# A change to a kernel

A Trainium2 kernel in raw Bass. Each change is traced through the code before it is run; then its result is given, and at the end why.

## The inputs

From the reference program:

~~~python
kernel_name = 'mk_xattn_ffn_d4_seqx_r4_9b000d'
~~~

The reference program's inputs, by name, type and shape:

~~~text
x: float32 [4, 512, 256]
ctx_1024: float32 [4, 512, 256]
fside_BxSxS2_0: float32 [4, 512, 512]
mask_1x1xSxS2_ik0: int32 [1, 1, 512, 512]
mask_1x1xSxS2_ic1: int32 [1, 1, 512, 512]
L0_xattn_wq: float32 [256, 256]
L0_xattn_bq: float32 [256]
L0_xattn_wk: float32 [256, 256]
L0_xattn_bk: float32 [256]
L0_xattn_wv: float32 [256, 256]
L0_xattn_bv: float32 [256]
L0_xattn_wo: float32 [256, 256]
L0_xattn_bo: float32 [256]
L0_ffn_gate_w: float32 [16, 256]
L0_ffn_w1: float32 [16, 256, 1024]
L0_ffn_w2: float32 [16, 1024, 256]
L1_xattn_w_q: float32 [256, 1024]
L1_xattn_b_q: float32 [1024]
L1_xattn_w_k: float32 [256, 1024]
L1_xattn_b_k: float32 [1024]
L1_xattn_w_v: float32 [256, 1024]
L1_xattn_b_v: float32 [1024]
L1_xattn_w_o: float32 [1024, 256]
L1_xattn_b_o: float32 [256]
L1_xattn_ln_g: float32 [256]
L1_xattn_ln_b: float32 [256]
L1_ffn_gate_w: float32 [32, 256]
L1_ffn_gate_b: float32 [32]
L1_ffn_w1: float32 [32, 257, 1024]
L1_ffn_w2: float32 [32, 1025, 256]
L2_xattn_Wq: float32 [256, 256]
L2_xattn_Wkv: float32 [512, 256]
L2_xattn_Wo: float32 [256, 256]
L2_ffn_gate_w: float32 [256, 8]
L2_ffn_bias: float32 [8]
L2_ffn_up_w: float32 [8, 256, 1024]
L2_ffn_up_b: float32 [8, 1024]
L2_ffn_down_w: float32 [8, 1024, 256]
L2_ffn_down_b: float32 [8, 256]
L2_ffn_sw_up: float32 [256, 1024]
L2_ffn_sb_up: float32 [1024]
L2_ffn_sw_down: float32 [1024, 256]
L2_ffn_sb_down: float32 [256]
L3_xattn_Wk: float32 [256, 256]
L3_xattn_bk: float32 [256]
L3_xattn_Wv: float32 [256, 256]
L3_xattn_bv: float32 [256]
L3_xattn_Wo: float32 [256, 256]
L3_xattn_bo: float32 [256]
L3_xattn_gammas: float32 [16, 1, 1]
L3_ffn_U1: float32 [256, 64]
L3_ffn_V1: float32 [64, 1024]
L3_ffn_b1: float32 [1024]
L3_ffn_U2: float32 [1024, 64]
L3_ffn_V2: float32 [64, 256]
L3_ffn_b2: float32 [256]
~~~

## The kernel

This version passes the check below. Parts that the changes do not touch are left out, as marked.

~~~python
from contextlib import ExitStack
import numpy as np
import concourse.bass as bass
from concourse import mybir
F32 = mybir.dt.float32
BF16 = mybir.dt.bfloat16
I32 = mybir.dt.int32
U32 = mybir.dt.uint32
ALU = mybir.AluOpType
ACT = mybir.ActivationFunctionType
AX = mybir.AxisListType
ds = bass.ds
P = 128
B, S, D = 4, 512, 256
N = B * S
NT = N // P
TB = S // P
KD = D // P
# ... lines 19 to 23 left out
        self.nc, self.dram, self.ctx = nc, dram, ctx
# ... lines 25 to 33 left out
    def sb(self, ctx, name, shape, dt):
        return ctx.enter_context(self.nc.sbuf_tensor(name, shape, dt))
    def ps(self, ctx, name, shape, dt):
        return ctx.enter_context(self.nc.psum_tensor(name, shape, dt))
    def sem(self, name):
        self.layer_sems.append(self.nc.alloc_semaphore(name=name))
        return self.layer_sems[-1]
# ... lines 41 to 48 left out
            def _(pool):
                for first, end in zip(starts, ends):
                    pool.sem_clear(range(first, end))
# ... lines 52 to 57 left out
    nc, dram = c.nc, c.dram
# ... lines 59 to 61 left out
        def _(sp):
            x = dram["x"].rearrange("(t p) d -> p t d", p=P)
            for n in range(B):
                sp.dma_start(c.x[:, n * TB:(n + 1) * TB, :], x[:, n * TB:(n + 1) * TB, :]).then_inc(x_loaded[n], 16)
            sp.dma_start(c.ident[:], dram["ident"]).then_inc(c.resident_loaded, 16)
            sp.dma_start(c.ctxT[:], dram["ctxT"].rearrange("(k p) t -> p k t", p=P)).then_inc(c.resident_loaded, 16)
        @block.vector
        def _(dve):
            nc.vector.memset(c.ones_row[:], 1.0)
            nc.vector.memset(c.ones_pp[:], 1.0)
            for t in range(NT):
                if t % TB == 0:
                    dve.wait_ge(x_loaded[t // TB], 16)
                nc.vector.bn_stats(c.stats[:, t, :], c.x[:, t, :])
            dve.wait_ge(c.resident_loaded, 32)
            nc.vector.tensor_copy(c.identb[:], c.ident[:])
# ... lines 78 to 80 left out
def layer_norm(c, owner, tag, loads=None, prepare=None):
    nc = c.nc
    c.xn = c.sb(owner, tag + "x_normed", [P, NT, D], F32)
    c.xnT = c.sb(owner, tag + "x_normed_T", [P, KD, N], F32)
    stats = c.stats
    with ExitStack() as ctx:
# ... lines 87 to 89 left out
        chain = c.sem(tag + "ln_chain")
# ... lines 91 to 97 left out
                def _(sp):
                    loads(sp)
# ... lines 100 to 121 left out
            def _(act):
                act.wait_ge(chain, 3)
                nc.scalar.activation(std[:], var[:], ACT.Sqrt).then_inc(std_done, 1)
                with act.Fori(0, NT // 2) as j:
                    act.wait_ge(turned, j + 1)
                    nc.scalar.copy(c.xnT[:, :, ds(j * 2 * P, 2 * P)],
                                   tp[:, ds(j % 2, 1), :].rearrange("p o (k t) -> p (o k) t", k=KD)
                                   ).then_inc(turn_free, 1)
# ... lines 130 to 140 left out
def project_split(c, ctx, tag, jobs, weights_loaded, n_loads, dest, rope=None):
    nc = c.nc
    NJ = len(jobs)
    R = 4
# ... lines 145 to 227 left out
            def _(pool):
                with pool.Fori(0, B) as b:
                    for j in range(NJ):
                        n = b * NJ + (j + 1)
                        pool.wait_ge(mid_done, n)
                        nc.gpsimd.tensor_tensor(parts[:, j % R, 2, :], rest[:, j % R, :], parts[:, j % R, 1, :],
                                                ALU.subtract).then_inc(lo_done, 1)
            @block.sync
            def _(sp):
                with sp.Fori(0, B) as b:
                    for j, (_, _, _, _, _, d, r) in enumerate(jobs):
                        sp.wait_ge(lo_done, b * NJ + (j + 1))
                        to = dest[d][:, r * P:(r + 1) * P, ds(b * S, S)].rearrange("n p t -> p n t")
                        sp.dma_start(to, parts[:, j % R, :, :]).then_inc(stored[j % R], 16)
                for i in range(R):
                    sp.wait_ge(stored[i], 16 * (B * NJ // R + 1))
# ... lines 244 to 292 left out
def attention(c, tag, dk, qs, ks, vaug, o_dram, mask=None):
# ... lines 294 to 307 left out
    with ExitStack() as ctx:
# ... lines 309 to 328 left out
        o_done, o_read, rden_done = (c.sem(tag + n) for n in ("o_done", "o_read", "rden_done"))
# ... lines 330 to 342 left out
        with nc.Block() as block:
# ... lines 344 to 527 left out
            def _(act):
# ... lines 529 to 545 left out
                def turned_copy(u, i):
                    act.wait_ge(oT_done, u + 1)
                    wait_pos(act, o_done, u + (-1))
                    nc.scalar.copy(oT[0:VW, i % 2, :], op[0:VW, :]).then_inc(oT_copied, 1)
# ... lines 550 to 553 left out
def output_projection(c, tag, HD, o_dram, wo, bo, loads, weights_loaded, n_loads, ln=None, eps=1e-6):
    nc = c.nc
    KO = HD // P
    with ExitStack() as ctx:
# ... lines 558 to 562 left out
        turned, copied, summed, added = (c.sem(tag + n) for n in ("o_turned", "o_copied", "o_summed", "o_added"))
# ... lines 564 to 574 left out
        with nc.Block() as block:
            @block.sync
            def _(sp):
                for t in range(NT):
                    wait_pos(sp, turned, t - 3)
                    sp.dma_start(o[:, t % 4, :], o_dram[t * P:(t + 1) * P, :]).then_inc(o_loaded[t % 4], 16)
                    if t == 1:
                        loads(sp)
# ... lines 583 to 617 left out
            def _(dve):
# ... lines 619 to 630 left out
                else:
                    rdone = c.sem(tag + "post_r")
# ... lines 633 to 655 left out
def attention_layer(c, tag, dk, names, scale, mask=None, rope=False, ln=None):
    nc, dram = c.nc, c.dram
# ... lines 658 to 663 left out
    with ExitStack() as ctx:
        loaded = c.sem(tag + "w_loaded")
# ... lines 666 to 673 left out
        with ExitStack() as wctx:
# ... lines 675 to 694 left out
            def loads(sp):
# ... lines 696 to 728 left out
def project_out(c, tag, HD, o_dram, wo_n, bo_n, ln):
    nc, dram = c.nc, c.dram
    with ExitStack() as ctx:
# ... lines 732 to 736 left out
        def loads(sp):
            sp.dma_start(wo[:], dram[wo_n].rearrange("(k p) n -> p k n", p=P)).then_inc(out_loaded, 16)
            if bo_n:
                sp.dma_start(bo[:], dram[bo_n].partition_broadcast(P)).then_inc(out_loaded, 16)
            if ln:
                for t, name in zip(lnp, ln):
                    sp.dma_start(t[:], dram[name].partition_broadcast(P)).then_inc(out_loaded, 16)
# ... lines 744 to 752 left out
        ones_set, done, counted = (c.sem(tag + n) for n in ("ones_set", "sums_done", "counted"))
        with nc.Block() as block:
            @block.vector
            def _(dve):
                nc.vector.memset(onesf[:], 1.0).then_inc(ones_set, 1)
                nc.vector.tensor_reduce(count[:], mq[:], AX.X, ALU.max).then_inc(counted, 1)
                dve.wait_ge(counted, 1)
                nc.vector.tensor_scalar(am[:], count[:], 0.0, None, ALU.is_lt)
                dve.wait_ge(done, 1)
                nc.vector.tensor_copy(vsum[:].rearrange("p (b w) -> p b w", b=B), vs[:, :, 0:W])
            @block.tensor
            def _(pe):
                pe.wait_ge(ones_set, 1)
                for b in range(B):
                    for t in range(TB):
                        last = nc.tensor.matmul(vs[:, b, 0:W], onesf[:],
                                                vaug[:, b * TB + t, :, :].rearrange("p h d -> p (h d)"),
                                                start=(t == 0), stop=(t == TB - 1))
                last.then_inc(done, 1)
# ... lines 772 to 787 left out
def expert_blocks(c, tag, blocks, NB, disp, eout, w1, w2, gelu, biases=None, expert_of=None):
    nc = c.nc
    FT = 8
    F = FT * P
    tiles = [(r, min(P, NB - r)) for r in range(0, NB, P)]
    NTL = len(tiles)
    NW, M = 3, 6
    with ExitStack() as ctx:
# ... lines 796 to 808 left out
        turned, copied, h_done, g_done, o_done, o_copied = (
# ... lines 810 to 816 left out
        def there(u):
            return not isinstance(u, int) or 0 <= u < blocks
        with nc.Block() as block:
            @block.sync
            def _(sp):
                def load_rows(u, w):
                    wait_pos(sp, turned, u + (1 - NW))
                    for n, (r, m) in enumerate(tiles):
                        sp.dma_start(rows[0:m, w, n, :], disp[ds(u * NB + r, m), :]).then_inc(r_loaded[w], 16)
                def load_weights(u, w):
# ... lines 827 to 830 left out
                    wait_pos(sp, g_done, u * FT + (1 - NW) * FT)
                    sp.dma_start(w1s[:, w, :, :].rearrange("p k n -> p (k n)"), at(w1)).then_inc(w1_loaded[w], 16)
# ... lines 833 to 835 left out
                    sp.dma_start(w2s[:, w, :, :].rearrange("p k n -> p (k n)"), at(w2)).then_inc(w2_loaded[w], 16)
                    if biases:
                        row = biases[1][e] if isinstance(e, int) else biases[1][ds(e, 1)].rearrange("o n -> (o n)")
                        sp.dma_start(b2s[:, w, :], row.partition_broadcast(P)).then_inc(w2_loaded[w], 16)
# ... lines 840 to 855 left out
            def _(pe):
# ... lines 857 to 864 left out
                def up(u, i):
                    pe.wait_ge(w1_loaded[i % NW], (u // NW) * WL + WL)
                    pe.wait_ge(copied, u + 1)
                    for j in range(FT // 2):
                        wait_pos(pe, g_done, u * FT + (2 * j + 2 - FT))
# ... lines 870 to 873 left out
                        last.then_inc(h_done, 1)
                def down(u, i):
                    pe.wait_ge(w2_loaded[i % NW], (u // NW) * WL + WL)
                    pe.wait_ge(g_done, u * FT + FT)
# ... lines 878 to 884 left out
                    last.then_inc(o_done, 1)
# ... lines 886 to 895 left out
            def _(act):
                def body(u, i):
# ... lines 898 to 901 left out
                    wait_pos(act, o_done, u + (-1))
                    for j in range(FT // 2):
                        act.wait_ge(h_done, u * (FT // 2) + (j + 1))
                        if biases:
                            for f in (2 * j, 2 * j + 1):
                                nc.scalar.activation(hT[:, i % 2, f, :], hp[:, j, f % 2, 0:NB], gelu,
                                                     bias=b1s[:, i % NW, f:f + 1]).then_inc(g_done, 1)
                        else:
                            nc.scalar.activation(hT[:, i % 2, 2 * j:2 * j + 2, :], hp[:, j, :, 0:NB], gelu
                                                 ).then_inc(g_done, 2)
                steps(act, blocks + 1, M, 4, body)
            @block.vector
            def _(dve):
                def turn_copy(u, i):
                    dve.wait_ge(turned, u + 1)
                    wait_pos(dve, h_done, u * (FT // 2) + (-(FT // 2)))
                    nc.vector.tensor_copy(rT[:, i % 2, :, :], tp[:, :, 0:NB]).then_inc(copied, 1)
                def finish(u, i):
# ... lines 920 to 923 left out
                    for n, (r, m) in enumerate(tiles):
                        if n < NTL - 1:
                            dve.wait_ge(o_tile, u * (NTL - 1) + (n + 1))
                        else:
                            dve.wait_ge(o_done, u + 1)
# ... lines 929 to 954 left out
def top1_experts(c):
    nc, dram = c.nc, c.dram
    tag = "L0f_"
    E, CAP = 16, 160
    SL = E * CAP
    ZR = 10
    disp = c.scratch(tag + "disp", (SL + N, D), F32)
    eout = c.scratch(tag + "eout", (SL, D), F32)
    with ExitStack() as ctx:
        slot_get = c.sb(ctx, tag + "slot_get", [P, NT], U32)
        weight = c.sb(ctx, tag + "weight", [P, NT], F32)
        with ExitStack() as lctx:
# ... lines 967 to 973 left out
            zero = c.sb(lctx, tag + "zero", [P, ZR * D], F32)
# ... lines 975 to 987 left out
            loaded, zeroed, cleared, lg_done, chain, exp_asked, exp_done, asked, rdone, put_ready = (
                c.sem(tag + n) for n in ("loaded", "zeroed", "cleared", "lg_done", "chain", "exp_asked",
                                               "exp_done", "ranks_asked", "ranks_done", "put_ready"))
            put_done = c.software_sem(tag + "put_done")
            with nc.Block() as block:
                @block.sync
                def _(sp):
# ... lines 995 to 999 left out
                    sp.wait_ge(zeroed, 1)
                    for r in range(0, SL, ZR * P):
                        sp.dma_start(disp[r:r + ZR * P, :].rearrange("(p r) d -> p (r d)", p=P), zero[:]
                                     ).then_inc(cleared, 16)
                @block.gpsimd
                def _(pool):
                    nc.gpsimd.memset(zero[:], 0.0).then_inc(zeroed, 1)
                    pool.wait_ge(put_ready, 1)
                    pool.wait_ge(cleared, 16 * SL // (ZR * P))
                    for t in range(NT):
                        nc.gpsimd.indirect_dma_start(
                            disp, bass.IndirectOffsetOnAxis(slot_put[:, t:t + 1], 0), c.xn[:, t, :], None
                        ).then_inc(put_done, 16)
                    pool.wait_ge(put_done, 16 * NT)
                @block.tensor
                def _(pe):
# ... lines 1016 to 1020 left out
                    last.then_inc(lg_done, 1)
                    pe.wait_ge(asked, 1)
                    flat = onehotb[:].rearrange("p t e -> p (t e)")
                    nc.tensor.matmul(rank_ps[:, 0:NT * E], trib[:], flat, start=True, stop=True)
                    nc.tensor.matmul(sums_ps[:, 0:NT * E], onesb[:], flat, start=True, stop=True).then_inc(rdone, 1)
                @block.scalar
                def _(act):
                    act.wait_ge(exp_asked, 1)
                    nc.scalar.activation(ex[:], ex[:], ACT.Exp).then_inc(exp_done, 1)
                @block.vector
                def _(dve):
# ... lines 1032 to 1035 left out
                    dve.wait_ge(lg_done, 1)
# ... lines 1037 to 1049 left out
                    dve.sem_inc(asked, 1)
                    dve.wait_ge(rdone, 1)
# ... lines 1052 to 1067 left out
                    nc.vector.tensor_copy(slot_put[:], put[:]).then_inc(put_ready, 1)
# ... lines 1069 to 1075 left out
                def _(pool):
                    for t in range(NT):
                        nc.gpsimd.indirect_dma_start(
                            got[:, t, :], None, eout, bass.IndirectOffsetOnAxis(slot_get[:, t:t + 1], 0)
                        ).then_inc(fetched[t], 16)
                @block.vector
                def _(dve):
                    for t in range(NT):
                        dve.wait_ge(fetched[t], 16)
                        nc.vector.scalar_tensor_tensor(c.x[:, t, :], got[:, t, :], weight[:, t:t + 1], c.x[:, t, :],
                                                       ALU.mult, ALU.add).then_inc(renewed, 1)
                        tile_stats(c, dve, renewed, t)
def expert_choice(c):
    nc, dram = c.nc, c.dram
    tag = "L1f_"
    E, F, FT = 32, 1024, 8
    o_dram = c.scratch(tag + "o", (B, E, D), F32)
    with ExitStack() as ctx:
# ... lines 1094 to 1096 left out
        with ExitStack() as lctx:
# ... lines 1098 to 1103 left out
            selT = c.sb(lctx, tag + "selT", [P, TB, P], F32)
            lps = c.ps(lctx, tag + "lps", [P, 512], F32)
            tps = c.ps(lctx, tag + "tps", [P, TB, P], F32)
            mps = c.ps(lctx, tag + "mps", [P, KD, 256], F32)
            loaded, lg_done, chain, nm_done, ex_done, sel_done, turned, copied, merged_done = (
                c.sem(tag + n) for n in ("loaded", "lg_done", "chain", "nm_done", "ex_done", "sel_done",
                                         "sel_turned", "sel_copied", "merged_done"))
            with nc.Block() as block:
                @block.sync
                def _(sp):
                    sp.dma_start(gate[:], dram["L1_gateT"].rearrange("(k p) e -> p k e", p=P)).then_inc(loaded, 16)
                    sp.dma_start(gate_b[:], dram["L1_gate_b"]).then_inc(loaded, 16)
                @block.tensor
                def _(pe):
# ... lines 1118 to 1123 left out
                    last.then_inc(lg_done, 1)
# ... lines 1125 to 1129 left out
                    for b in range(B):
                        for k in range(KD):
                            for t in range(TB):
                                last = nc.tensor.matmul(mps[:, k, b * E:(b + 1) * E],
                                                        c.xn[:, b * TB + t, k * P:(k + 1) * P],
# ... lines 1135 to 1138 left out
                def _(act):
                    act.wait_ge(nm_done, 1)
                    nc.scalar.activation(ex[:], lg[:], ACT.Exp, bias=nm[:], accum_out=den[:]).then_inc(ex_done, 1)
                @block.vector
                def _(dve):
                    link = linker(dve, chain)
                    dve.wait_ge(lg_done, 1)
# ... lines 1146 to 1160 left out
        with ExitStack() as ectx:
            NW = 4
            w1s = c.sb(ectx, tag + "w1s", [P, NW, KD, F], F32)
# ... lines 1164 to 1166 left out
            h = c.sb(ectx, tag + "h", [B, 2, F], F32)
            hb = c.sb(ectx, tag + "hT_biased", [P, 2, FT, B], F32)
            hT = c.sb(ectx, tag + "hT", [P, 2, FT, B], F32)
            hps = c.ps(ectx, tag + "hps", [P, 2, F], F32)
# ... lines 1171 to 1174 left out
            m_ready, h_done, h_copied, hT_done, b_done, g_done, o_done, o_copied = (
                c.sem(tag + n) for n in ("m_ready", "h_done", "h_copied", "hT_done", "b_done", "g_done", "o_done",
# ... lines 1177 to 1185 left out
            def there(u):
                return not isinstance(u, int) or 0 <= u < E
            with nc.Block() as block:
                @block.sync
                def _(sp):
                    def body(u, w):
                        if not there(u):
                            return
                        wait_pos(sp, o_done, u + (1 - NW))
# ... lines 1195 to 1203 left out
                def _(pool):
                    def body(u, i):
                        if there(u):
                            wait_pos(pool, h_done, u + (-1))
                            nc.gpsimd.tensor_copy(mu[:, i % 2, :, :], merged[:, :, ds(u, 1), :].rearrange(
                                "p k o b -> p k (o b)")).then_inc(m_ready, 1)
                    experts(pool, body)
                @block.tensor
                def _(pe):
                    def up(u, w):
# ... lines 1214 to 1216 left out
                        for n in range(F // 512):
# ... lines 1218 to 1221 left out
                        last.then_inc(h_done, 1)
# ... lines 1223 to 1230 left out
                    def down(u, w):
                        pe.wait_ge(w2_loaded[w], (u // NW) * 16 + 16)
                        pe.wait_ge(g_done, u + 1)
# ... lines 1234 to 1237 left out
                        last.then_inc(o_done, 1)
# ... lines 1239 to 1249 left out
                def _(act):
                    def body(u, i):
                        if there(u + (-1)):
                            v, j = u + (-1), (i + 1) % 2
                            act.wait_ge(b_done, v + 1)
                            wait_pos(act, o_done, v + (-1))
                            nc.scalar.activation(hT[:, j, :, :], hb[:, j, :, :], ACT.Gelu).then_inc(g_done, 1)
                        if there(u):
                            act.wait_ge(h_done, u + 1)
# ... lines 1259 to 1262 left out
                def _(dve):
                    def body(u, i):
                        if there(u + (-1)):
                            v, j, w = u + (-1), (i + 1) % 2, (i + 3) % 4
                            dve.wait_ge(hT_done, v + 1)
                            wait_pos(dve, g_done, v + (-1))
# ... lines 1269 to 1271 left out
                        if there(u + (-2)):
                            v = u + (-2)
                            dve.wait_ge(o_done, v + 1)
# ... lines 1275 to 1277 left out
        with ExitStack() as octx:
            o = c.sb(octx, tag + "o_by_batch", [P, B, D], F32)
            b2 = c.sb(octx, tag + "b2", [P, D], F32)
            cleared, staged, moved = (c.sem(tag + n) for n in ("o_cleared", "o_staged", "o_moved"))
            acc = c.ps(octx, tag + "oacc", [P, 2, 512], F32)
            biased, summed, added = (c.sem(tag + n) for n in ("obiased", "osummed", "oadded"))
            with nc.Block() as block:
                @block.sync
                def _(sp):
                    sp.dma_start(b2[:], dram["L1_w2_last"]).then_inc(moved, 16)
                    sp.dma_start(o_dram, stage[:]).then_inc(staged, 16)
                    sp.wait_ge(staged, 16)
                    sp.wait_ge(cleared, 1)
                    for b in range(B):
                        sp.dma_start(o[b * E:(b + 1) * E, b, :], o_dram[b]).then_inc(moved, 16)
                @block.tensor
                def _(pe):
                    pe.wait_ge(biased, B)
                    for t in range(NT):
                        b, st = t // TB, t % TB
                        wait_pos(pe, added, t - 1)
                        nc.tensor.matmul(acc[:, t % 2, 0:D], sel[:, st * P:(st + 1) * P], o[:, b, :], start=True, stop=True).then_inc(summed, 1)
                @block.vector
                def _(dve):
                    nc.vector.memset(o[:], 0.0).then_inc(cleared, 1)
                    dve.wait_ge(moved, 16 * (B + 1))
                    for b in range(B):
                        rows = slice(b * E, (b + 1) * E)
                        nc.vector.tensor_tensor(o[rows, b, :], o[rows, b, :], b2[rows, :], ALU.add
                                                ).then_inc(biased, 1)
                    for t in range(NT):
                        dve.wait_ge(summed, t + 1)
                        nc.vector.tensor_tensor(c.x[:, t, :], c.x[:, t, :], acc[:, t % 2, 0:D], ALU.add
                                                ).then_inc(added, 1)
                        tile_stats(c, dve, added, t)
def low_rank_ffn(c):
    nc, dram = c.nc, c.dram
    tag = "L3f_"
    F, FT, R = 1024, 8, 64
    with ExitStack() as ctx:
        layer_norm(c, ctx, tag)
        u1 = c.sb(ctx, tag + "u1", [P, KD, R], F32)
        v1 = c.sb(ctx, tag + "v1", [R, F], F32)
        b1 = c.sb(ctx, tag + "b1", [P, FT], F32)
        u2 = c.sb(ctx, tag + "u2", [P, FT, R], F32)
        v2 = c.sb(ctx, tag + "v2", [R, D], F32)
        b2 = c.sb(ctx, tag + "b2", [P, D], F32)
# ... lines 1325 to 1331 left out
        loaded, p_done, p_copied, h_done, g_done, q_done, q_copied, o_done, added = (
            c.sem(tag + n) for n in ("loaded", "p_done", "p_copied", "h_done", "g_done", "q_done", "q_copied",
                                          "o_done", "added"))
        biased = c.sem(tag + "x_biased")
        with nc.Block() as block:
            @block.sync
            def _(sp):
                sp.dma_start(u1[:], dram["L3_U1"].rearrange("(k p) r -> p k r", p=P)).then_inc(loaded, 16)
                sp.dma_start(v1[:], dram["L3_V1"]).then_inc(loaded, 16)
                sp.dma_start(b1[:], dram["L3_b1"]).then_inc(loaded, 16)
                sp.dma_start(u2[:], dram["L3_U2"].rearrange("(f p) r -> p f r", p=P)).then_inc(loaded, 16)
                sp.dma_start(v2[:], dram["L3_V2"]).then_inc(loaded, 16)
                sp.dma_start(b2[:], dram["L3_b2"].partition_broadcast(P)).then_inc(loaded, 16)
            @block.tensor
            def _(pe):
# ... lines 1347 to 1353 left out
                for b in range(B):
                    pe.wait_ge(p_copied, b + 1)
                    for f in range(FT):
                        n = b * FT + f
                        wait_pos(pe, g_done, n - 3)
                        nc.tensor.matmul(hps[:, n % 4, :], v1[:, f * P:(f + 1) * P], pT[:, b % 2, :], start=True,
                                         stop=True).then_inc(h_done, 1)
                        if f >= 2:
                            pe.wait_ge(g_done, n - 1)
                            nc.tensor.matmul(qps[0:R, :], u2[:, f - 2, :], hT[:, f - 2, :], start=(f == 2), stop=False)
                    for f in (FT - 2, FT - 1):
                        pe.wait_ge(g_done, b * FT + f + 1)
# ... lines 1366 to 1371 left out
                    for t in range(TB):
                        n = b * TB + t
                        wait_pos(pe, added, n - 1)
                        nc.tensor.matmul(ops[:, n % 2, 0:D], qT[:, b % 2, t * P:(t + 1) * P], v2[:], start=True,
                                         stop=True).then_inc(o_done, 1)
            @block.scalar
            def _(act):
                act.wait_ge(loaded, 96)
                for b in range(B):
                    wait_pos(act, q_done, b)
                    for f in range(FT):
                        n = b * FT + f
                        act.wait_ge(h_done, n + 1)
                        nc.scalar.activation(hT[:, f, :], hps[:, n % 4, :], ACT.Gelu_apprx_tanh, bias=b1[:, f:f + 1]
                                             ).then_inc(g_done, 1)
            @block.vector
            def _(dve):
                dve.wait_ge(loaded, 96)
                nc.vector.tensor_tensor(c.x[:], c.x[:], b2[:].unsqueeze(1).to_broadcast([P, NT, D]), ALU.add
# ... lines 1391 to 1394 left out
                for b in range(B):
# ... lines 1396 to 1400 left out
                    for t in range(TB):
                        n = b * TB + t
                        dve.wait_ge(o_done, n + 1)
                        nc.vector.tensor_tensor(c.x[:, n, :], c.x[:, n, :], ops[:, n % 2, 0:D], ALU.add
                                                ).then_inc(added, 1)
def top2_experts(c):
    nc, dram = c.nc, c.dram
    tag = "L2f_"
    E, F, FT, BLK = 8, 1024, 8, 128
    NBLK = (2 * N + E * (BLK - 1)) // BLK
    NBLK += NBLK % 2
    SL = NBLK * BLK
    ZR = 10
    SHIFT = BLK.bit_length() - 1
    disp = c.scratch(tag + "disp", (SL, D), F32)
    eout = c.scratch(tag + "eout", (SL, D), F32)
    with ExitStack() as ctx:
        slots = [c.sb(ctx, f"{tag}slots{j}", [P, NT], U32) for j in range(2)]
        weights = [c.sb(ctx, f"{tag}weight{j}", [P, NT], F32) for j in range(2)]
# ... lines 1420 to 1426 stand in the diff
                tri = c.sb(rctx, tag + "tri", [P, P], F32)
                trib = c.sb(rctx, tag + "trib", [P, P], BF16)
                onesb = c.sb(rctx, tag + "onesb", [P, P], BF16)
                iota = c.sb(rctx, tag + "iota", [P, 16], F32)
                starts = c.sb(rctx, tag + "block_starts", [P, NBLK], F32)
                zero = c.sb(rctx, tag + "zero", [P, ZR * D], F32)
                mx = c.sb(rctx, tag + "mx", [P, NT, 8], F32)
                ix = c.sb(rctx, tag + "ix", [P, NT, 8], U32)
                lg, oh0, oh1, both, pre_a, pre_b, tmp = (c.sb(rctx, f"{tag}big{n}", [P, NT, E], F32) for n in range(7))
                onehotb = c.sb(rctx, tag + "onehotb", [P, NT, E], BF16)
                ixf, den, rden, rank = (c.sb(rctx, f"{tag}sm{n}", [P, NT], F32) for n in range(4))
                count, padded, ends, off = (c.sb(rctx, f"{tag}ex{n}", [P, E], F32) for n in range(4))
                counti = c.sb(rctx, tag + "counti", [P, E], I32)
                zeros8 = c.sb(rctx, tag + "zeros8", [P, E], F32)
                held = c.sb(rctx, tag + "held", [P, NBLK, E], F32)
# ... lines 1442 to 1450 stand in the diff
                    def _(sp):
                        sp.dma_start(gate[:], dram["L2_gate"].rearrange("(k p) e -> p k e", p=P)).then_inc(loaded, 16)
                        sp.dma_start(bias[:], dram["L2_bias"].partition_broadcast(P)).then_inc(loaded, 16)
                        sp.dma_start(tri[:], dram["tri"]).then_inc(loaded, 16)
                        sp.dma_start(iota[:], dram["iota16"]).then_inc(loaded, 16)
                        sp.dma_start(starts[:], dram["block_starts"][:, 0:NBLK]).then_inc(loaded, 16)
                        sp.wait_ge(zeroed, 1)
                        for r in range(0, SL, ZR * P):
                            sp.dma_start(disp[r:r + ZR * P, :].rearrange("(p r) d -> p (r d)", p=P), zero[:]
                                         ).then_inc(cleared, 16)
# ... lines 1461 to 1474 stand in the diff
                        for t in range(NT):
                            for k in range(KD):
                                last = nc.tensor.matmul(lps[:, t, :], c.xnT[:, k, t * P:(t + 1) * P], gate[:, k, :],
                                                        start=(k == 0), stop=(k == KD - 1))
                        last.then_inc(lg_done, 1)
                        pe.wait_ge(asked, 1)
                        nc.tensor.matmul(rank_ps, trib[:], onehotb[:], start=True, stop=True)
                        nc.tensor.matmul(sums_ps, onesb[:], onehotb[:], start=True, stop=True).then_inc(rdone, 1)
                    @block.scalar
                    def _(act):
                        act.wait_ge(sg_asked, 1)
                        nc.scalar.activation(lg[:], lg[:], ACT.Sigmoid).then_inc(sg_done, 1)
                    @block.vector
                    def _(dve):
                        link = linker(dve, chain)
# ... lines 1490 to 1494 left out
                        dve.wait_ge(lg_done, 1)
                        nc.vector.tensor_tensor(lg[:], lps, bias[:].unsqueeze(1).to_broadcast(shape), ALU.add
                                                ).then_inc(sg_asked, 1)
                        dve.wait_ge(sg_done, 1)
# ... lines 1499 to 1507 left out
                        for j, oh in enumerate((oh0, oh1)):
                            nc.vector.scalar_tensor_tensor(weights[j][:], mx[:, :, j], 0.1, rden[:], ALU.mult, ALU.mult)
# ... lines 1510 to 1514 left out
                        dve.sem_inc(asked, 1)
                        dve.wait_ge(rdone, 1)
# ... lines 1517 to 1525 left out
                        link(nc.vector.tensor_tensor(ranks[:], ranks[:], rank_ps, ALU.add))
                        link(nc.vector.tensor_tensor(ranks[:], ranks[:], off[:].unsqueeze(1).to_broadcast(shape),
                                                     ALU.add))
                        for j, oh in enumerate((oh0, oh1)):
                            link(nc.vector.tensor_tensor(tmp[:], ranks[:], oh[:], ALU.mult))
# ... lines 1531 to 1543 stand in the diff
            got = [c.sb(gctx, f"{tag}got{j}", [P, 4, D], F32) for j in range(2)]
            big = c.sb(gctx, tag + "max_abs", [P, NT], F32)
            rbig = c.sb(gctx, tag + "recip_max", [P, NT], F32)
            fetched = [c.software_sem(f"{tag}fetched{n}") for n in range(4)]
            added, summed, bigs, renewed = (c.sem(tag + n) for n in ("added", "y_first", "y_bigs", "x_renewed"))
            with nc.Block() as block:
                @block.gpsimd
                def _(pool):
                    for t in range(NT):
                        wait_pos(pool, added, t - 3)
                        for j in range(2):
                            nc.gpsimd.indirect_dma_start(
                                got[j][:, t % 4, :], None, eout, bass.IndirectOffsetOnAxis(slots[j][:, t:t + 1], 0)
                            ).then_inc(fetched[t % 4], 16)
                @block.vector
                def _(dve):
                    for t in range(NT):
                        dve.wait_ge(fetched[t % 4], 32 * (t // 4 + 1))
                        nc.vector.scalar_tensor_tensor(y[:, t, :], got[0][:, t % 4, :], weights[0][:, t:t + 1],
                                                       y[:, t, :], ALU.mult, ALU.add).then_inc(summed, 1)
                        dve.wait_ge(summed, t + 1)
                        nc.vector.scalar_tensor_tensor(y[:, t, :], got[1][:, t % 4, :], weights[1][:, t:t + 1],
                                                       y[:, t, :], ALU.mult, ALU.add).then_inc(added, 1)
                        dve.wait_ge(added, t + 1)
# ... lines 1568 to 1570 left out
                    nc.vector.tensor_scalar(big[:], big[:], 1e-6, None, ALU.add).then_inc(bigs, 1)
                    dve.wait_ge(bigs, NT + 1)
                    nc.vector.reciprocal(rbig[:], big[:]).then_inc(bigs, 1)
                    dve.wait_ge(bigs, NT + 2)
                    for t in range(NT):
                        nc.vector.scalar_tensor_tensor(c.x[:, t, :], y[:, t, :], rbig[:, t:t + 1], c.x[:, t, :],
# ... lines 1577 to 1603 stand in the diff
                def down(b):
                    pe.wait_ge(g_done, FT * (b + 1))
                    for t in range(TB):
                        n = b * TB + t
                        wait_pos(pe, added, n - 1)
                        for f in range(FT):
                            last = nc.tensor.matmul(ops[:, n % 2, 0:D], hT[:, b % 2, f, t * P:(t + 1) * P], w2[:, f, :],
                                                    start=(f == 0), stop=(f == FT - 1))
                        last.then_inc(o_done, 1)
                for b in range(B):
                    for f in range(FT):
                        n = b * FT + f
                        wait_pos(pe, g_done, n - 3)
                        for k in range(KD):
                            last = nc.tensor.matmul(hps[:, n % 4, :], w1[:, k, f * P:(f + 1) * P],
                                                    c.xnT[:, k, b * S:(b + 1) * S], start=(k == 0),
                                                    stop=(k == KD - 1))
                        last.then_inc(h_done, 1)
# ... lines 1622 to 1625 left out
            def _(act):
                act.wait_ge(loaded, 64)
                for b in range(B):
                    wait_pos(act, o_done, TB * (b - 1))
                    for f in range(FT):
                        n = b * FT + f
                        act.wait_ge(h_done, n + 1)
                        nc.scalar.activation(hT[:, b % 2, f, :], hps[:, n % 4, :], ACT.Gelu, bias=b1[:, f:f + 1]
                                             ).then_inc(g_done, 1)
            @block.vector
            def _(dve):
                dve.wait_ge(loaded, 64)
                nc.vector.tensor_scalar(b2s[:], b2[:], 0.1, None, ALU.mult).then_inc(scaled, 1)
                dve.wait_ge(scaled, 1)
                for n in range(NT):
                    dve.wait_ge(o_done, n + 1)
                    nc.vector.scalar_tensor_tensor(y[:, n, :], ops[:, n % 2, 0:D], 0.1, b2s[:], ALU.mult, ALU.add
                                                   ).then_inc(added, 1)
def distance_weights(c, ctx, tag, apart, g2):
    nc, dram = c.nc, c.dram
    with ExitStack() as ctx:
# ... lines 1647 to 1649 left out
        loaded = [c.sem(f"{tag}pd_loaded{b}") for b in range(B)]
        cl, sig_done, exp_done, chain, e_asked, e_done, l_asked, l_done = (
            c.sem(tag + n) for n in ("consts_loaded", "sig_done", "wexp_done", "g_chain", "e_asked", "ge_done",
                                          "l_asked", "l_done"))
        with nc.Block() as block:
            @block.sync
            def _(sp):
                for b in range(B):
                    sp.dma_start(apart[:, b * TB:(b + 1) * TB, :], dram["pdiff"][b * S:(b + 1) * S, :].rearrange(
                        "(t p) k -> p t k", p=P)).then_inc(loaded[b], 16)
                sp.dma_start(distance[:], dram["distance"].rearrange("(t p) k -> p t k", p=P)).then_inc(cl, 16)
                sp.dma_start(gam[:], dram["gammas"].partition_broadcast(P)).then_inc(cl, 16)
# ... lines 1662 to 1676 left out
            def _(dve):
                link = linker(dve, chain)
# ... lines 1679 to 1691 left out
def distance_attention(c, tag, qs, ks, vaug, o_dram, mask, apart, g2):
# ... lines 1693 to 1699 left out
    M = 6
# ... lines 1701 to 1703 left out
    with ExitStack() as ctx:
# ... lines 1705 to 1726 left out
        names = ("group_ready s_done m_done nm_done e_done lc_done rl_done sc_done f_done y_done ln_done z_done "
                 "eff_done clip_done sf_done nm2_done p_done t_done t_copied oT_done oT_copied o_done o_read "
                 "v_ready amv_done amo_done rd_done rdm_done cleared half_free").split()
# ... lines 1730 to 1732 left out
        (group_ready, s_done, m_done, nm_done, e_done, lc_done, rl_done, sc_done, f_done, y_done, ln_done, z_done,
         eff_done, clip_done, sf_done, nm2_done, p_done, t_done, t_copied, oT_done, oT_copied, o_done, o_read,
         v_ready, amv_done, amo_done, rd_done, rdm_done, cleared, half_free) = (sm[n] for n in names)
# ... lines 1736 to 1747 left out
        def there(p):
            return not isinstance(p, int) or 0 <= p < NP
        with nc.Block() as block:
            @block.sync
            def _(sp):
# ... lines 1753 to 1761 left out
                for g in range(4 * B):
                    load_group(g // 4, g % 4, 8 * (g - 1) if g >= 2 else 0)
                    if g >= 1:
                        sp.wait_ge(group_loaded[(g - 1) % 2], 12 * 16 * ((g - 1) // 2 + 1))
                        sp.sem_inc(group_ready, 1)
# ... lines 1767 to 1771 left out
                    if g >= 4 and g % 4 == 2:
                        b = g // 4 - 1
                        sp.wait_ge(o_stored[b % 2], 16 * (b // 2 + 1))
                        sp.sem_inc(half_free, 1)
                sp.wait_ge(group_loaded[1], 12 * 16 * 2 * B)
                sp.sem_inc(group_ready, 1)
# ... lines 1778 to 1783 left out
            def _(pe):
# ... lines 1785 to 1794 left out
                def turn_probs(p, i, n):
                    pe.wait_ge(p_done, p * 2 + (n + 1))
                    wait_pos(pe, t_copied, p * 2 + n)
                    for kt in range(TB):
                        last = nc.tensor.transpose(tp[:, kt, :], fz[:, i, n, kt * P:(kt + 1) * P], c.ident[:])
                    last.then_inc(t_done, 1)
# ... lines 1801 to 1808 left out
                def turn_o(p, i):
# ... lines 1810 to 1813 left out
                    last.then_inc(o_done, 1)
                def body(p, i):
                    j = (i - 2) % M
                    if there(p + (-4)):
                        turn_o(p + (-4), (i - 4) % M)
                    if there(p + (-2)):
                        turn_probs(p + (-2), j, 0)
                    if there(p + (-3)):
                        weigh(p + (-3), (i - 3) % M)
                    if there(p + 2):
                        scores(p + 2, (i + 2) % M)
                    if there(p + (-2)):
                        turn_probs(p + (-2), j, 1)
                scores(0, 0)
                scores(1, 1)
                steps(pe, body)
            @block.gpsimd
            def _(pool):
                def distance(p, i):
                    pool.wait_ge(f_done, p * 2 + 2)
                    w = apart[:, ds((p // (2 * H)) * TB + 2 * (i % 2), 2), :]
                    nc.gpsimd.tensor_tensor(fz[:, i, :, :], fz[:, i, :, :], w, ALU.mult).then_inc(y_done, 1)
# ... lines 1836 to 1861 left out
                pool.sem_inc(half_free, 2)
# ... lines 1863 to 1865 left out
            def _(act):
# ... lines 1867 to 1884 left out
                    for n in range(2):
                        nc.scalar.activation(fz[:, i, n, :], fz[:, i, n, :], ACT.Exp, bias=nm2[:, i, n:n + 1]
                                             ).then_inc(p_done, 1)
                def turned_copy(p, i):
                    act.wait_ge(oT_done, p + 1)
# ... lines 1890 to 1901 stand in the diff
                act.wait_ge(cleared, 1)
                first_exp(0, 0)
                steps(act, body)
            @block.vector
            def _(dve):
# ... lines 1907 to 1909 left out
                nc.vector.memset(tiny[:], 1e-18).then_inc(cleared, 1)
                dve.wait_ge(cleared, 1)
# ... lines 1912 to 1946 left out
                def copy_probs(p, i, n):
                    dve.wait_ge(t_done, p * 2 + (n + 1))
                    if n == 0:
                        wait_pos(dve, oT_done, p + (-1))
                    nc.vector.tensor_copy(pT[:, i % 2, :, n * P:(n + 1) * P], tp[:]).then_inc(t_copied, 1)
                def add_masked(p, i):
                    dve.wait_ge(o_done, p + 1)
# ... lines 1954 to 1965 left out
                def body(p, i):
# ... lines 1967 to 1977 left out
                    if last:
                        faded(p + (-1), (i - 1) % M, 1)
                    if there(p + (-2)):
                        copy_probs(p + (-2), (i - 2) % M, 0)
                    if last:
                        negate_maxima(p + (-1), (i - 1) % M)
                    if there(p + 1):
                        behind(p + 1, (i + 1) % M)
                    if there(p + 2):
                        maxima(p + 2, (i + 2) % M)
                    if there(p + 1):
                        fade_scale(p + 1, (i + 1) % M)
                    if there(p + 2):
                        clear_maxima(p + 2, (i + 2) % M)
                    if there(p + (-2)):
                        copy_probs(p + (-2), (i - 2) % M, 1)
                for p in range(2):
                    maxima(p, p)
                    clear_maxima(p, p)
                behind(0, 0)
                fade_scale(0, 0)
                steps(dve, body)
def distance_layer(c):
    nc, dram = c.nc, c.dram
# ... lines 2002 to 2006 left out
    with ExitStack() as ctx:
# ... lines 2008 to 2014 left out
        loaded = c.sem(tag + "w_loaded")
        with ExitStack() as wctx:
# ... lines 2017 to 2023 left out
            def loads(sp):
                for w, n in ((wk, "L3_wkT"), (wv, "L3_wvT")):
                    sp.dma_start(w[:], dram[n].rearrange("(k p) n -> p k n", p=P)).then_inc(loaded, 16)
                sp.dma_start(bk[:], dram["L3_bk"]).then_inc(loaded, 16)
                sp.dma_start(bv[:], dram["L3_bv"].partition_broadcast(P)).then_inc(loaded, 16)
                sp.dma_start(row_mask[:], dram["row_mask"]).then_inc(loaded, 16)
                sp.dma_start(mi[:], dram["mask1"].rearrange("(t p) k -> p t k", p=P)).then_inc(mload, 16)
# ... lines 2031 to 2035 left out
            layer_norm(c, wctx, tag, loads, prepare)
# ... lines 2037 to 2050 left out
            def _(sp):
                sp.dma_start(out.rearrange("(t p) d -> p t d", p=P), c.x[:]).then_inc(stored, 16)
                sp.wait_ge(stored, 16)
# ... lines 2054 to 2086 left out
def host_layout(i):
# ... lines 2088 to 2131 left out
    d["L2_sw1"], d["L2_sw2"] = i["L2_ffn_sw_up"], i["L2_ffn_sw_down"]
    d["L2_sb1"], d["L2_sb2"] = cols(i["L2_ffn_sb_up"]), i["L2_ffn_sb_down"]
# ... lines 2134 to 2155 left out
    arrays, dram = {}, {}
    for name, v in host_layout(inputs).items():
        arrays[f"in_{name}"] = v
        dram[name] = nc.dram_tensor(f"in_{name}", v.shape, mybir.dt.from_np(v.dtype), kind="ExternalInput").ap()
# ... lines 2160 to 2163 left out
~~~

## The check

Each version is built for the chip and then run in the instruction-level simulator with its race detector on. The run must end, and the outputs must be finite and agree with the reference within bounds. A version can fail by a data race, a semaphore race, a deadlock, NaN or inf, wrong values, a read of memory that it has not written, or a refusal by the build. The simulator fills memory that was never written with NaN and refuses most reads of bytes that still belong to an earlier tile.

## Change 1, to the kernel above

~~~diff
--- before.py
+++ after.py
@@ -1420,7 +1420,18 @@
         block_expert = c.sb(ctx, tag + "block_expert", [1, NBLK], I32)
         y = c.sb(ctx, tag + "y", [P, NT, D], F32)
         with ExitStack() as lctx:
-            layer_norm(c, lctx, tag)
+            sw1 = c.sb(lctx, tag + "sw1", [P, KD, F], F32)
+            sw2 = c.sb(lctx, tag + "sw2", [P, FT, D], F32)
+            sb1 = c.sb(lctx, tag + "sb1", [P, FT], F32)
+            sb2 = c.sb(lctx, tag + "sb2", [P, D], F32)
+            shared = (sw1, sw2, sb1, sb2)
+            shared_loaded = c.sem(tag + "s_loaded")
+            def loads(sp):
+                sp.dma_start(sw1[:], dram["L2_sw1"].rearrange("(k p) r -> p k r", p=P)).then_inc(shared_loaded, 16)
+                sp.dma_start(sw2[:], dram["L2_sw2"].rearrange("(f p) r -> p f r", p=P)).then_inc(shared_loaded, 16)
+                sp.dma_start(sb1[:], dram["L2_sb1"]).then_inc(shared_loaded, 16)
+                sp.dma_start(sb2[:], dram["L2_sb2"].partition_broadcast(P)).then_inc(shared_loaded, 16)
+            layer_norm(c, lctx, tag, loads)
             with ExitStack() as rctx:
                 gate = c.sb(rctx, tag + "gate", [P, KD, E], F32)
                 bias = c.sb(rctx, tag + "bias", [P, E], F32)
@@ -1442,9 +1453,9 @@
                 be = c.sb(rctx, tag + "be", [P, NBLK], F32)
                 lps, rank_ps, sums_ps = (c.ps(rctx, tag + n, [P, 512], F32)[:, 0:NT * E].rearrange(
                     "p (t e) -> p t e", e=E) for n in ("logits", "rank_ps", "sums_ps"))
-                loaded, zeroed, cleared, lg_done, chain, sg_asked, sg_done, asked, rdone, put_ready = (
+                loaded, zeroed, cleared, lg_done, chain, sg_asked, sg_done, asked, rdone = (
                     c.sem(tag + n) for n in ("loaded", "zeroed", "cleared", "lg_done", "chain", "sigmoid_asked",
-                                                   "sigmoid_done", "ranks_asked", "ranks_done", "put_ready"))
+                                             "sigmoid_done", "ranks_asked", "ranks_done"))
                 put_done = c.software_sem(tag + "put_done")
                 with nc.Block() as block:
                     @block.sync
@@ -1461,14 +1472,6 @@
                     @block.gpsimd
                     def _(pool):
                         nc.gpsimd.memset(zero[:], 0.0).then_inc(zeroed, 1)
-                        pool.wait_ge(put_ready, 1)
-                        pool.wait_ge(cleared, 16 * SL // (ZR * P))
-                        for j in range(2):
-                            for t in range(NT):
-                                nc.gpsimd.indirect_dma_start(
-                                    disp, bass.IndirectOffsetOnAxis(slots[j][:, t:t + 1], 0), c.xn[:, t, :], None
-                                ).then_inc(put_done, 16)
-                        pool.wait_ge(put_done, 2 * 16 * NT)
                     @block.tensor
                     def _(pe):
                         pe.wait_ge(loaded, 80)
@@ -1531,13 +1534,20 @@
                             link(nc.vector.tensor_reduce(rank[:], tmp[:], AX.X, ALU.add))
                             link(nc.vector.tensor_scalar(rank[:], rank[:], -1.0, None, ALU.add))
                             link(nc.vector.tensor_copy(slots[j][:], rank[:]))
-                        dve.sem_inc(put_ready, 1)
                         link(nc.vector.tensor_tensor(held[:], starts[:].unsqueeze(2).to_broadcast([P, NBLK, E]),
                                                      ends[:].unsqueeze(1).to_broadcast([P, NBLK, E]), ALU.is_ge))
                         link(nc.vector.tensor_reduce(be[:], held[:], AX.X, ALU.add))
                         link(nc.vector.tensor_scalar(be[:], be[:], float(E - 1), None, ALU.min))
                         nc.vector.tensor_copy(block_expert[:], be[0:1, :])
-            shared_expert(c, tag, y)
+            def put_tokens(pool):
+                pool.wait_ge(cleared, 16 * SL // (ZR * P))
+                for j in range(2):
+                    for t in range(NT):
+                        nc.gpsimd.indirect_dma_start(
+                            disp, bass.IndirectOffsetOnAxis(slots[j][:, t:t + 1], 0), c.xn[:, t, :], None
+                        ).then_inc(put_done, 16)
+                pool.wait_ge(put_done, 2 * 16 * NT)
+            shared_expert(c, tag, y, shared, shared_loaded, put_tokens)
         expert_blocks(c, tag, NBLK, BLK, disp, eout, dram["L2_w1"], dram["L2_w2"], ACT.Gelu,
                       (dram["L2_b1"], dram["L2_b2"]), block_expert)
         with ExitStack() as gctx:
@@ -1577,27 +1587,21 @@
                                                        ALU.mult, ALU.add).then_inc(renewed, 1)
                     for t in range(NT):
                         tile_stats(c, dve, renewed, t)
-def shared_expert(c, tag, y):
-    nc, dram = c.nc, c.dram
+def shared_expert(c, tag, y, weights, loaded, put_tokens):
+    nc = c.nc
+    w1, w2, b1, b2 = weights
     F, FT = 1024, 8
     with ExitStack() as ctx:
-        w1 = c.sb(ctx, tag + "sw1", [P, KD, F], F32)
-        w2 = c.sb(ctx, tag + "sw2", [P, FT, D], F32)
-        b1 = c.sb(ctx, tag + "sb1", [P, FT], F32)
-        b2 = c.sb(ctx, tag + "sb2", [P, D], F32)
         b2s = c.sb(ctx, tag + "sb2s", [P, D], F32)
         hT = c.sb(ctx, tag + "shT", [P, 2, FT, S], F32)
         hps = c.ps(ctx, tag + "shps", [P, 4, 512], F32)
         ops = c.ps(ctx, tag + "sops", [P, 2, 512], F32)
-        loaded, h_done, g_done, o_done, added, scaled = (
-            c.sem(tag + n) for n in ("s_loaded", "s_h_done", "s_g_done", "s_o_done", "s_added", "s_scaled"))
+        h_done, g_done, o_done, added, scaled = (
+            c.sem(tag + n) for n in ("s_h_done", "s_g_done", "s_o_done", "s_added", "s_scaled"))
         with nc.Block() as block:
-            @block.sync
-            def _(sp):
-                sp.dma_start(w1[:], dram["L2_sw1"].rearrange("(k p) r -> p k r", p=P)).then_inc(loaded, 16)
-                sp.dma_start(w2[:], dram["L2_sw2"].rearrange("(f p) r -> p f r", p=P)).then_inc(loaded, 16)
-                sp.dma_start(b1[:], dram["L2_sb1"]).then_inc(loaded, 16)
-                sp.dma_start(b2[:], dram["L2_sb2"].partition_broadcast(P)).then_inc(loaded, 16)
+            @block.gpsimd
+            def _(pool):
+                put_tokens(pool)
             @block.tensor
             def _(pe):
                 pe.wait_ge(loaded, 64)
@@ -1890,12 +1894,12 @@
                     wait_pos(act, o_done, p + (-1))
                     nc.scalar.copy(oT[0:VW, i % 2, :], op[0:VW, 0:2 * P]).then_inc(oT_copied, 1)
                 def body(p, i):
-                    if there(p + (-4)):
-                        turned_copy(p + (-4), (i - 4) % M)
                     if there(p + 1):
                         first_exp(p + 1, (i + 1) % M)
                     if there(p):
                         fade(p, i)
+                    if there(p + (-3)):
+                        turned_copy(p + (-3), (i - 3) % M)
                     if there(p + (-1)):
                         last_exp(p + (-1), (i - 1) % M)
                 nc.scalar.preload_act_table_set("natural_log_exp_and_others")
~~~

### Trace

1. The diff, hunk by hunk.
 - Hunk 1: `sw1`, `sw2`, `sb1`, `sb2` are allocated in `lctx` ahead of `layer_norm`. Four DMAs on `shared_loaded` are issued through its `loads` hook.
 - Hunk 2: the `put_ready` semaphore goes.
 - Hunk 3: the pool's waits on `put_ready` and `cleared`, the 32 scatters into `disp` and the wait on `put_done` leave the routing block.
 - Hunk 4: `dve.sem_inc(put_ready, 1)` goes. `put_tokens` is defined after `rctx` closes and passed to `shared_expert`.
 - Hunk 5: `shared_expert` drops its own weights and sync body and gains a pool body. It still allocates `b2s`, `hT`, `hps`, `ops`.
 - Hunk 6: in `distance_attention` the ACT `turned_copy` goes from p-4, first in the body, to p-3, between `fade` and `last_exp`.

2. Weights. `pe.wait_ge(loaded, 64)` and the ACT and DVE waits of 64 now read `shared_loaded`. Four DMAs at 16 each give 64, and 64 is the full count, which the Trainium skill's DMA page requires before data counts as landed. The tiles live in `lctx`, which encloses both the loads and `shared_expert`, so no later tile takes their bytes while they are in use. Sizes per partition: 2·1024·4 = 8192, 8·256·4 = 8192, 32 and 1024 bytes, 17440 in all, newly live beside the layer norm and routing buffers. `hT` at 32768 already coexisted with the same weights later on, so growth is modest and no sum is needed.

3. Scatter operands. Is `slots[j]` written before the pool reads it? `link(nc.vector.tensor_copy(slots[j][:], rank[:]))` is in the DVE body of the routing block, and further linked instructions follow it. The pool reads it in the next block, after the engines leave the first. `slots` is owned by `ctx` and `c.xn` by `lctx`; both are live, and `pool.wait_ge(put_done, 2 * 16 * NT)` = 512 keeps the pool in the block until all 32 scatters have landed. Does `disp` get zeros after tokens? NBLK = (4096 + 1016)//128 = 39, made even 40; SL = 5120; ZR·P = 1280; four clears, 64 on `cleared`. `put_tokens` waits for 64 first. The scatter destination is ordered.

4. The removed block took waits with it. In the routing block the old pool body waited `cleared` ≥ 64 before that block could end. What remains there is `nc.gpsimd.memset(zero[:], 0.0).then_inc(zeroed, 1)` only. SP does `sp.wait_ge(zeroed, 1)`, then issues four DMAs `disp[r:r + ZR * P, :] ... zero[:]` with `.then_inc(cleared, 16)`, and its body ends with no wait. PE waits `loaded` and `asked`; ACT waits `sg_asked`; the printed DVE waits are on `lg_done`, `sg_done`, `rdone` and its chain. No printed line in the block waits on `cleared` any longer.

5. Is the source `zero` still protected while those four DMAs read it? `zero` belongs to `rctx`, which closes before `shared_expert` is called. The DMAs may still be in flight: the Trainium skill's DMA page says the ordering available is the completion semaphore, and issue on a queue does not mean the bytes have moved. Each clear is 1280·1024 bytes, about 1.3 MB. The printed code elsewhere ends store bodies with an explicit wait, for instance `sp.wait_ge(stored, 16)` after the output DMA, so leaving a block is not used as a DMA wait.

6. Which bytes does the next owner take? `rctx` and the `ctx` of `shared_expert` both start from the same point, right after `lctx`'s tiles, if scoped allocation reuses freed space in order. In `rctx`, per partition: gate 64, bias 32, tri 512, trib 256, onesb 256, iota 64, starts 160, total 1344 (other small tiles may sit ahead in unprinted order). `zero` is then about 1344 to 11584. In `shared_expert`: `b2s` 0 to 1024, `hT` 1024 to 33792. `hT` covers all of `zero`, and padding of a few hundred bytes does not change that.

7. Run the first trips. ACT, b = 0, f = 0: waits `loaded` 64 and `h_done` 1, writes `hT[:, 0, 0, :]`, bytes 1024 to 3072. f = 1 writes 3072 to 5120, up to f = 5 reaching past 11584. None of PE's waits (`loaded`, `g_done`), ACT's (`loaded`, `h_done`, `o_done`) or DVE's (`loaded`, `o_done`, `scaled`) involves `cleared`. The only waiter is the pool, `pool.wait_ge(cleared, 64)` in `put_tokens`, and the pool signals nothing to ACT, PE or DVE. Thus the DMA reads of `zero` and the ACT writes of `hT` touch the same bytes with no path between them. The previous version had that path through the pool and the end of the routing block.

8. Could another path order them? The SP queue issues nothing in `shared_expert` now, and `shared_loaded` was raised earlier, in the layer norm. The DVE lines left out of the routing block are not printed; their role in the rank computation needs no `cleared`. The race stands on the printed lines.

9. The ACT move. At step p, ACT `turned_copy(p-3)` waits `oT_done` ≥ p-2, set by PE `weigh(p-3)` in its step p. Before that, PE does `turn_o(p-4)`, whose copy ACT made at step p-1, and `turn_probs(p-2, 0)`, whose `p_done` comes from ACT `last_exp(p-2)` at step p-1. The copies of p-3 on DVE belong to its step p-1. For p = 10: `turned_copy(7)` needs `weigh(7)`, which rests on ACT step 9, on DVE step 9 and the head of its step 10, and on Pool step 10. `wait_pos(act, o_done, 6)` needs `turn_o(5)`, PE step 9. The slot `(i - 3) % M` with M = 6 keeps the parity of `i % 2`. At p = 3 the first copy is of 0, and the last copy, NP-1, falls at p = NP+2, within the span the old offset used. No cycle appears.

10. Weighing. Weights, scatter order and the ACT move close. The open place is the freed `zero` read by four DMAs while `hT` is written over it; the scatter would still work, and zeros might even land right in time, but the accesses have no order, which the race detector looks for on any schedule. The expected first failure is a data race in SBUF between a clear DMA and an activation.

Verdict before the run: it fails with a data race (chance of passing: 13 in 100).

### Result

The version failed with a data race.

~~~text
RaceCondition: Single-core race (core 0)
WRITE(L2f_shT) without proper synchronization with prior op READ(L2f_zero) that updates L2f_cleared to 64, but this WRITE only waited on L2f_cleared >= 0 since its last clear or decrement (272 increments before that are not counted). The prior op is SDMA packets on HWDGE queue of SP (qSPDynamicHW) engines 0,1,2,3,4,5,6,7,8,9,10,11,12,13,14,15 (#951 on engine 0).
Prior Instruction I-13033 :  SP DMACopy out=[dt.float32@L2f_disp_set+983040:[[2560, 128], [1, 2560]]] in=[dt.float32@L2f_zero_set:[[2560, 128], [1, 2560]]] queue=qSPDynamicHW mode=Copy oob_is_err=True cce_op=AluOpType.bypass single_packet=False ant_dge_precooked=True  update:S[L2f_cleared]+=16
Current Instruction I-13562 : ACT Activation wait:S[L2f_s_h_done]>=1 out=[dt.float32@L2f_shT_set:[[8192, 128], [1, 512]]] in=[dt.float32@L2f_shps_set:[[2048, 128], [1, 512]], dt.float32@L2f_sb1_set:[[8, 128], [1, 1]], 1, 0] func=ActivationFunctionType.Gelu  update:S[L2f_s_g_done]++1
~~~

## Trying a fix

Steps 4 to 7 found this. The prior read is the fourth clear, at `disp` offset 983040 = 3840·256; the activation writing `L2f_shT` waits only for `s_h_done`. The routing block must again hold `cleared` ≥ 64 before `rctx` frees `zero`; its pool body can, leaving the scatters moved.

~~~diff
--- before.py
+++ after.py
@@ -1473,4 +1473,5 @@
                     def _(pool):
                         nc.gpsimd.memset(zero[:], 0.0).then_inc(zeroed, 1)
+                        pool.wait_ge(cleared, 16 * SL // (ZR * P))
                     @block.tensor
                     def _(pe):
~~~

The pool leaves the routing block only at the full 64, so every read of `zero` comes before the next block's writes to `hT`. SP needs only `zeroed`, which the pool raises first, so no cycle arises. The wait in `put_tokens` stays and is met at once, and no tile is added. The remaining risk is a fault hidden behind this one, chiefly in the moved `turned_copy`, whose printed waits still order both `oT` slots. Chance of passing: 85 in 100.

The patched version passed the check.

The run confirms that the race is gone and that the moved scatters and the moved `turned_copy` pass with it; the patched version was not run on a chip. The patch cures the fault. It gives up overlap of the clears with `shared_expert`; holding `zero` in `lctx` would keep that, at 10240 bytes per partition.

## Why change 1 failed

A tile's bytes may pass to a new owner only if the new owner's writes are ordered behind the DMAs that read it; for the SP clears and the ACT writes here, that order comes from a wait on the clears' full count that the new writer is ordered behind. The race message shows this, and the Trainium skill's DMA page names the completion semaphore. The pool's wait before the routing block's end gave that order. On a chip a clear could put activations in `disp`; this depends on timing and was not run.

The trace in hindsight. The trace's verdict was right; steps 4 to 7 decided it. The result confirms the overlap, which step 6 had assumed from scoped allocation ("if scoped allocation reuses freed space in order").

Step 6's list of sizes is right. Its hedge "(other small tiles may sit ahead in unprinted order)" is false: the diff and the listing print every `rctx` tile from `gate` to `zero` in order, so `zero` follows 1344 bytes of tiles.

Step 7's byte ranges are right: f = 5 starts at 1024 + 5·2048 = 11264 and ends at 13312, past 11584. Its list of PE's waits is incomplete: `down` also has `wait_pos(pe, added, n - 1)`. DVE raises `added` without waiting on `cleared`, so the conclusion stands.

Step 9's remark that `(i - 3) % M` "keeps the parity of `i % 2`" is false as worded: with M = 6 it has the opposite parity to the `i` of `body`. It has the parity of p-3, the item being copied, and that is what picks the `oT` slot.

Step 9 rested partly on left-out lines. The patched version keeps the ACT move as the change made it and passed, so the check found no fault there.

To carry over. When a wait on DMA completion moves to a later block, check whether a tile that the DMA reads or writes belongs to a scope that closes before that wait, and who is allocated over its bytes.
